# A change to a kernel

A Trainium2 kernel in Tile for eight cores. Each change is traced through the code before it is run; then its result is given, and at the end why.

## The inputs

From the reference program:

~~~python
kernel_name = 'mk_audio_tower_d2_tok_audfeat512_r4_5506f5'
~~~

The reference program's inputs, by name, type and shape, before any split over the cores:

~~~text
x: bfloat16 [64, 375, 128]
L0_tok_g1: bfloat16 [128]
L0_tok_b1: bfloat16 [128]
L0_tok_Wq: bfloat16 [4, 128, 128]
L0_tok_bq: bfloat16 [4, 128]
L0_tok_Wk: bfloat16 [4, 128, 128]
L0_tok_bk: bfloat16 [4, 128]
L0_tok_Wv: bfloat16 [4, 128, 128]
L0_tok_bv: bfloat16 [4, 128]
L0_tok_Wo: bfloat16 [512, 128]
L0_tok_bo: bfloat16 [128]
L0_tok_g2: bfloat16 [128]
L0_tok_b2: bfloat16 [128]
L0_tok_Wf: bfloat16 [128, 128]
L0_tok_bf: bfloat16 [128]
L0_attn_W: bfloat16 [128, 128]
L0_attn_b: bfloat16 [128]
L0_ffn_Ins_tk: bfloat16 [1, 16, 128]
L0_ffn_gate_w: bfloat16 [128, 8]
L0_ffn_expert_w: bfloat16 [8, 128, 128]
L0_ffn_expert_b: bfloat16 [8, 128]
L0_ffn_gamma_w: bfloat16 [8, 128]
L0_ffn_beta_w: bfloat16 [8, 128, 128]
L0_ffn_rmod_w: bfloat16 [128, 8]
L1_ffn_Wg: bfloat16 [128, 8]
L1_ffn_W1: bfloat16 [8, 128, 256]
L1_ffn_b1: bfloat16 [8, 256]
L1_ffn_W2: bfloat16 [8, 256, 128]
L1_ffn_b2: bfloat16 [8, 128]
~~~

## The kernel

This version passes the check below.

~~~python
import numpy as np
from concourse import mybir
import concourse.bass as bass
A = mybir.ActivationFunctionType
O = mybir.AluOpType
X = mybir.AxisListType.X
f32 = mybir.dt.float32
f16 = mybir.dt.float16
bf16 = mybir.dt.bfloat16
NB = 8
T = 247
P = 124
NF = 124
EPS = 1e-5
def input_shard_spec():
    return {"x": (("core_a", "core_b", "hbm"), None, None)}
def _tables():
    p = np.arange(P)
    f = np.arange(NF)
    dft = np.zeros((P, 2, 2, NF))
    icos = np.zeros((NF, 2, P))
    isin = np.zeros((NF, 2, P))
    wf = np.where(f == 0, 1.0, 2.0)
    for i in range(2):
        t = 2 * p + i
        ang = 2 * np.pi * np.outer(t, f) / T
        ok = (t < T).astype(np.float64)[:, None]
        dft[:, i, 0] = np.cos(ang) * ok / 16
        dft[:, i, 1] = np.sin(ang) * ok / 16
        icos[:, i] = (np.cos(ang) * wf[None, :]).T * 16 / T
        isin[:, i] = (np.sin(ang) * wf[None, :]).T * 16 / T
    c = np.cos(2 * np.pi * np.outer(f, f) / T)
    corr = c * wf[:, None]
    ctab = c * wf[None, :] / 7.0
    t32 = np.concatenate([dft.reshape(P, -1), corr, ctab], 1).astype(np.float32)
    t16 = np.concatenate([icos.reshape(NF, -1), isin.reshape(NF, -1)], 1).astype(np.float16)
    iota = np.broadcast_to((np.arange(64) + 1.0)[None, :, None], (P, 64, 8))
    iota = np.where(iota > 61, -5.0, iota).reshape(P, 512).astype(np.float16)
    jj = np.arange(128) % 64 + 1.0
    jj = np.where(jj > 61, -5.0, jj)
    blk = (np.arange(128)[:, None] // 8 == np.arange(8)[None, :]).astype(np.float64)
    eye = np.concatenate([np.eye(128), jj[:, None], np.zeros((128, 3)), blk], 1).astype(np.float32)
    return t32, t16, iota, eye
def kernel(tc, ins, outs):
    nc = tc.nc
    out = outs[0]
    V, S, G, TE = nc.vector, nc.scalar, nc.gpsimd, nc.tensor
    t32, t16, iota_np, eye = _tables()
    d_t32 = nc.inline_tensor(t32, name="tab32")
    d_t16 = nc.inline_tensor(t16, name="tab16")
    d_iota = nc.inline_tensor(iota_np, name="tabiota")
    d_eye = nc.inline_tensor(eye, name="tabeye")
    with (
        tc.tile_pool(name="const", bufs=1) as cp,
        tc.tile_pool(name="work", bufs=1) as wp,
        tc.psum_pool(name="ps", bufs=4) as pp,
        tc.tile_pool(name="dram", bufs=4, space=bass.MemoryType.DRAM) as dp,
    ):
        zcm = tc.tile_pool(name="prep", bufs=1)
        zp = zcm.__enter__()
        bank = ["psA", "psB"]
        def psum(shape, dt=f32, g=None):
            if g is None:
                bank.reverse()
                tag = bank[0]
            else:
                tag = "psA" if g == 0 else "psB"
            return pp.tile(shape, dt, name="ps", tag=tag)
        S.preload_act_table_set("natural_log_exp_and_others")
        xk = cp.tile([128, NB, 128], bf16, name="xk")
        xq = cp.tile([P, NB, 2, 128], bf16, name="xq")
        xin = ins["x"]
        I = {k[3:] if k.startswith("L0_") else k: ins[k][tuple(slice(None) for _ in ins[k].shape)] for k in ins}
        def load_x(h):
            bs = slice(4 * h, 4 * h + 4)
            nc.sync.dma_start(out=xk[:, bs, :], in_=xin[bs, :128, :].rearrange("b t d -> t b d"))
            nc.sync.dma_start(
                out=xq[:123, bs, :, :].rearrange("p b i d -> p b (i d)"),
                in_=xin[bs, 128:374, :].rearrange("b (p i) d -> p b (i d)", i=2),
            )
        def load(name, shape, ap, dt=bf16, eng=None):
            t = zp.tile(shape, dt, name="w_" + name)
            (eng or nc.sync).dma_start(out=t[:], in_=ap)
            return t
        wq = load("wq", [128, 4, 128], I["tok_Wq"].rearrange("h d e -> d h e"), eng=nc.scalar)
        load_x(0)
        wk = load("wk", [128, 4, 128], I["tok_Wk"].rearrange("h d e -> d h e"), eng=nc.scalar)
        nc.sync.dma_start(
            out=xq[123:124, :, :, :],
            in_=xin[:, 374:375, :].rearrange("b t d -> t b d").unsqueeze(2).broadcast_to([1, NB, 2, 128]),
        )
        idj = cp.tile([128, 140], f32, name="idj")
        nc.scalar.dma_start(out=idj[:], in_=d_eye[:])
        vrA = zp.tile([11, 128], bf16, name="vrA")
        row = lambda nm: I[nm].rearrange("(o d) -> o d", o=1)
        nc.sync.dma_start(out=vrA[0:1, :], in_=row("tok_g1"))
        nc.sync.dma_start(out=vrA[1:2, :], in_=row("tok_b1"))
        nc.sync.dma_start(out=vrA[2:6, :], in_=I["tok_bq"])
        wv = load("wv", [128, 4, 128], I["tok_Wv"].rearrange("h d e -> d h e"), eng=nc.scalar)
        nc.sync.dma_start(out=vrA[6:10, :], in_=I["tok_bv"])
        nc.sync.dma_start(out=vrA[10:11, :], in_=row("tok_bo"))
        wo = load("wo", [128, 4, 128], I["tok_Wo"].rearrange("(h e) d -> e h d", h=4), eng=nc.scalar)
        load_x(1)
        wf = load("wf", [128, 128], I["tok_Wf"][:, :])
        vrB = zp.tile([4, 128], bf16, name="vrB")
        for k, nm in enumerate(["tok_g2", "tok_b2", "tok_bf", "attn_b"]):
            nc.sync.dma_start(out=vrB[k : k + 1, :], in_=row(nm))
        ident32 = idj[:, 0:128]
        jcol = idj[:, 128:129]
        ident16 = cp.tile([128, 128], f16, name="ident16")
        identb = cp.tile([128, 128], bf16, name="identb")
        V.tensor_copy(identb[:], ident32)
        V.tensor_copy(ident16[:], ident32)
        ones16 = cp.tile([128, 128], f16, name="ones16")
        V.memset(ones16[:], 1.0)
        ones1 = cp.tile([1, 128], f32, name="ones1")
        V.memset(ones1[:], 1.0)
        negb = cp.tile([1, 128], bf16, name="negb")
        V.memset(negb[:], -1.0)
        zblk = cp.tile([128, 8, 8], f16, name="zblk")
        V.memset(zblk[:], 0.0)
        for j in range(8):
            V.memset(zblk[:, j, j : j + 1], 1.0)
        epsc = cp.tile([128, 1], f32, name="epsc")
        V.memset(epsc[:], EPS)
        fl = lambda t: t[:].rearrange("p a b -> p (a b)")
        def trans4(src):
            ps = psum([128, 4, 128], bf16)
            for h in range(4):
                TE.transpose(ps[:, h, :], src[:, h, :], identb[:])
            return ps
        pq = trans4(wq)
        pk = trans4(wk)
        pv = trans4(wv)
        vr32 = zp.tile([11, 128], f32, name="vr32")
        V.tensor_copy(vr32[:], vrA[:])
        ps = psum([128, 144])
        TE.transpose(ps[:, 0:11], vr32[:], ident32[:11, :11])
        TE.matmul(ps[:, 16:144], ident32[:11, 0:1].broadcast_to([11, 128]), vr32[:], start=True, stop=True)
        v32 = zp.tile([128, 11], f32, name="v32")
        V.tensor_copy(v32[:], ps[:, 0:11])
        gb32 = cp.tile([128, 128], f32, name="gb32")
        V.tensor_copy(gb32[:], ps[:, 16:144])
        g1c = v32[:, 0:1]
        gs = zp.tile([128, 1], f32, name="gs")
        V.tensor_scalar(out=gs[:], in0=g1c, scalar1=float(128 ** -0.5), scalar2=None, op0=O.mult)
        b1b = zp.tile([128, 1], bf16, name="b1b")
        V.tensor_copy(b1b[:], v32[:, 1:2])
        ps_u = psum([128, 16])
        for h in range(4):
            TE.matmul(ps_u[:, h : h + 1], wq[:, h, :], b1b[:], start=True, stop=True)
        for h in range(4):
            TE.matmul(ps_u[:, 4 + h : 5 + h], wv[:, h, :], b1b[:], start=True, stop=True)
        bqv = zp.tile([128, 8], f32, name="bqv")
        V.tensor_tensor(out=bqv[:], in0=ps_u[:, 0:8], in1=v32[:, 2:10], op=O.add)
        wkT32 = zp.tile([128, 4, 128], f32, name="wkT32")
        S.copy(wkT32[:], pk[:])
        wqc = zp.tile([128, 4, 128], f32, name="wqc")
        V.tensor_tensor(out=wqc[:], in0=pq[:], in1=gb32[:].unsqueeze(1).broadcast_to([128, 4, 128]), op=O.mult)
        V.tensor_tensor(out=wqc[:, :, 1:128], in0=wqc[:, :, 1:128], in1=wqc[:, :, 0:1].broadcast_to([128, 4, 127]), op=O.subtract)
        V.tensor_copy(wqc[:, :, 0:1], bqv[:, 0:4].unsqueeze(2))
        at_hi = cp.tile([128, 4, 128], f16, name="at_hi")
        at_lo = cp.tile([128, 4, 128], f16, name="at_lo")
        ps_a = psum([128, 4, 128])
        for h in range(4):
            TE.matmul(ps_a[:, h, :], wkT32[:, h, :], wqc[:, h, :], start=True, stop=True)
        S.activation(at_hi[:], ps_a[:], A.Copy, scale=gs[:])
        V.scalar_tensor_tensor(out=at_lo[:], in0=ps_a[:], scalar=gs[:], in1=at_hi[:], op0=O.mult, op1=O.subtract)
        wvT = zp.tile([128, 4, 128], bf16, name="wvT")
        S.copy(wvT[:], pv[:])
        vo_hi = cp.tile([128, 4, 128], f16, name="vo_hi")
        vo_lo = cp.tile([128, 4, 128], f16, name="vo_lo")
        ps_v = psum([128, 4, 128])
        for h in range(4):
            TE.matmul(ps_v[:, h, :], wvT[:, h, :], wo[:, h, :], start=True, stop=True)
        S.activation(vo_hi[:], ps_v[:], A.Copy, scale=g1c)
        V.scalar_tensor_tensor(out=vo_lo[:], in0=ps_v[:], scalar=g1c, in1=vo_hi[:], op0=O.mult, op1=O.subtract)
        bvh = zp.tile([128, 2, 4], bf16, name="bvh")
        V.tensor_copy(bvh[:, 0, :], bqv[:, 4:8])
        V.tensor_tensor(out=bvh[:, 1, :], in0=bqv[:, 4:8], in1=bvh[:, 0, :], op=O.subtract)
        s2 = zp.tile([11, 1], f32, name="s2")
        V.tensor_tensor(out=s2[:], in0=ident32[:11, 1:2], in1=ident32[:11, 10:11], op=O.add)
        ps_c = psum([1, 128])
        TE.matmul(ps_c[:], s2[:], vr32[:], start=True, stop=False)
        for k in range(2):
            for h in range(4):
                TE.matmul(ps_c[:], bvh[:, k, h : h + 1], wo[:, h, :], start=False, stop=(k == 1 and h == 3))
        crow = zp.tile([1, 128], f32, name="crow")
        S.copy(crow[:], ps_c[:])
        ps_c = psum([128, 128])
        TE.matmul(ps_c[:], ones1[:], crow[:], start=True, stop=True)
        crowB = cp.tile([128, 128], f32, name="crowB")
        S.copy(crowB[:], ps_c[:])
        W = {}
        def prep_b():
            vB32 = zp.tile([4, 128], f32, name="vB32")
            V.tensor_copy(vB32[:], vrB[:])
            ps = psum([128, 4])
            TE.transpose(ps[:], vB32[:], ident32[:4, :4])
            g2b2 = zp.tile([128, 4], f32, name="g2b2")
            V.tensor_copy(g2b2[:], ps[:])
            wff = zp.tile([128, 128], f32, name="wff")
            S.copy(wff[:], wf[:])
            L = zp.tile([128, 128], f32, name="Lf")
            V.tensor_scalar(out=L[:], in0=ident32, scalar1=g2b2[:, 0:1], scalar2=None, op0=O.mult)
            V.tensor_scalar(out=L[0:1, :], in0=L[0:1, :], scalar1=g2b2[0:1, 0:1], scalar2=None, op0=O.subtract)
            V.tensor_copy(L[:, 0:1], g2b2[:, 1:2])
            sel2 = zp.tile([4, 128], f32, name="sel2")
            V.memset(sel2[:], 0.0)
            V.tensor_copy(sel2[:, 0:1], ident32[:4, 2:3])
            ps = psum([128, 128])
            TE.matmul(ps[:], L[:], wff[:], start=True, stop=False)
            TE.matmul(ps[:], sel2[:], vB32[:], start=False, stop=True)
            W["wft"] = cp.tile([128, 128], f32, name="wft")
            V.tensor_copy(W["wft"][:], ps[:])
            aw = load("aw", [128, 128], I["attn_W"][:, :])
            ps = psum([128, 128])
            TE.matmul(ps[:], identb[:], aw[:], start=True, stop=False)
            TE.matmul(ps[:], negb[:], aw[0:1, :], start=False, stop=False)
            V.memset(sel2[:], 0.0)
            V.tensor_copy(sel2[:, 0:1], ident32[:4, 3:4])
            TE.matmul(ps[:], sel2[:], vB32[:], start=False, stop=True)
            W["aw32"] = cp.tile([128, 128], f32, name="aw32")
            V.tensor_copy(W["aw32"][:], ps[:])
        tab32 = cp.tile([P, 2 * 2 * NF + 2 * NF], f32, name="tab32")
        tab16 = cp.tile([P, 2, 2, P], f16, name="tab16")
        iota16 = cp.tile([P, 64, 8], f16, name="iota16")
        dft = tab32[:, 0 : 4 * NF].rearrange("p (i f) -> p i f", i=2)
        corrt = tab32[:, 4 * NF : 5 * NF]
        ctab = tab32[:, 5 * NF : 6 * NF]
        we = cp.tile([128, 8, 128], f16, name="we")
        gwt = cp.tile([128, 8], f16, name="gwt")
        wgt = cp.tile([128, 8], f16, name="wgt")
        w1t = cp.tile([128, 8, 256], f16, name="w1t")
        w2t = cp.tile([128, 8, 2, 128], f16, name="w2t")
        b2blk = cp.tile([64, 8, 128], f16, name="b2blk")
        def prep_c():
            nc.sync.dma_start(out=tab32[:], in_=d_t32[:])
            nc.sync.dma_start(out=tab16[:].rearrange("p a b c -> p (a b c)"), in_=d_t16[:])
            insk = load("insk", [16, 128], I["ffn_Ins_tk"][0, :, :])
            gmw = zp.tile([128, 16], bf16, name="gmw")
            nc.sync.dma_start(out=gmw[:, 8:16], in_=I["ffn_rmod_w"][:, :])
            gmr = load("gmr", [8, 128], I["ffn_gamma_w"])
            gw = load("gw", [128, 8], I["ffn_gate_w"][:, :])
            gw0 = load("gw0", [128, 8], I["ffn_gate_w"][0, :].partition_broadcast(128))
            ew = load("ew", [128, 8, 128], I["ffn_expert_w"].rearrange("e l d -> l e d"))
            ebr = load("ebr", [1, 8, 128], I["ffn_expert_b"].rearrange("(o e) d -> o e d", o=1))
            btw = load("btw", [128, 8, 128], I["ffn_beta_w"].rearrange("e h d -> h e d"))
            wg2 = load("wg2", [128, 8], I["L1_ffn_Wg"][:, :])
            wg20 = load("wg20", [128, 8], I["L1_ffn_Wg"][0, :].partition_broadcast(128))
            o16 = zp.tile([16, 1], bf16, name="o16")
            V.memset(o16[:], 1.0 / 16)
            e0 = zp.tile([1, 128], bf16, name="e0")
            V.memset(e0[:], 0.0)
            V.memset(e0[:, 0:1], 1.0)
            ps = psum([128, 8], bf16)
            TE.transpose(ps[:], gmr[:], identb[:8, :8])
            V.tensor_copy(gmw[:, 0:8], ps[:])
            ps_i = psum([128, 1])
            TE.matmul(ps_i[:], insk[:], o16[:], start=True, stop=True)
            im = zp.tile([128, 2], bf16, name="im")
            V.tensor_copy(im[:, 0:1], ps_i[:])
            V.tensor_tensor(out=im[:, 1:2], in0=ps_i[:], in1=im[:, 0:1], op=O.subtract)
            ps_g = psum([128, 16])
            for k in range(2):
                TE.matmul(ps_g[:], im[:, k : k + 1].broadcast_to([128, 128]), gmw[:], start=(k == 0), stop=(k == 1))
            gam = zp.tile([128, 16], f32, name="gam")
            V.tensor_copy(gam[:], ps_g[:])
            for q in range(2):
                es = slice(4 * q, 4 * q + 4)
                ps = psum([128, 4, 128])
                TE.matmul(ps[:], identb[:], ew[:, es, :], start=True, stop=False)
                TE.matmul(ps[:], negb[:], ew[0:1, es, :], start=False, stop=False)
                TE.matmul(ps[:], e0[:], ebr[:, es, :], start=False, stop=True)
                ps_b = psum([1, 4, 128])
                for k in range(2):
                    TE.matmul(ps_b[:], im[:, k : k + 1], btw[:, es, :], start=(k == 0), stop=(k == 1))
                V.tensor_tensor(out=we[:, es, :], in0=ps[:], in1=gam[:, es].unsqueeze(2).broadcast_to([128, 4, 128]), op=O.mult)
                V.tensor_tensor(out=we[0:1, es, :], in0=we[0:1, es, :], in1=ps_b[:], op=O.add)
            V.tensor_tensor(out=gwt[:], in0=gw[:], in1=gw0[:], op=O.subtract)
            V.tensor_copy(gwt[0:1, :], gam[0:1, 8:16])
            V.tensor_tensor(out=wgt[:], in0=wg2[:], in1=wg20[:], op=O.subtract)
        def prep_d():
            nc.sync.dma_start(out=iota16[:].rearrange("p a b -> p (a b)"), in_=d_iota[:])
            w1 = load("w1", [128, 8, 256], I["L1_ffn_W1"].rearrange("e h f -> h e f"))
            w10 = load("w10", [128, 8, 256], I["L1_ffn_W1"][:, 0, :].partition_broadcast(128))
            b1r = load("b1r", [1, 8, 256], I["L1_ffn_b1"].rearrange("(o e) f -> o e f", o=1))
            w2 = load("w2", [128, 8, 2, 128], I["L1_ffn_W2"].rearrange("e (t f) h -> f e t h", t=2))
            b2t = zp.tile([64, 128], bf16, name="b2t")
            nc.sync.dma_start(out=b2t[:], in_=I["L1_ffn_b2"].unsqueeze(0).broadcast_to([8, 8, 128]))
            G.tensor_tensor(out=w1t[:], in0=w1[:], in1=w10[:], op=O.subtract)
            G.tensor_copy(w1t[0:1, :, :], b1r[:])
            G.tensor_copy(w2t[:], w2[:])
            G.tensor_tensor(out=b2blk[:], in0=b2t[:].unsqueeze(1).broadcast_to([64, 8, 128]), in1=idj[:64, 132:140].unsqueeze(2).broadcast_to([64, 8, 128]), op=O.mult)
        osb = []
        for u in range(NB // 2):
            t = cp.tile([128, 2, 2, 128], bf16, name=f"osb{u}")
            G.memset(t[96:128, :, :, :], 0.0)
            osb.append(t)
        def ln_stats(srcs, n, parts, name, u):
            st = wp.tile([128, n, 6], f32, name="st_" + name, tag=f"st{u}")
            mv = wp.tile([128, n, 2], f32, name="mv_" + name, tag=f"mv{u}")
            for j, s in enumerate(srcs):
                V.bn_stats(out=st[:parts[j], j, :], in_=s)
            for j, s in enumerate(srcs):
                V.bn_aggr(out=mv[:parts[j], j, :], in_=st[:parts[j], j, :])
            rs = wp.tile([128, n], f32, name="rs_" + name, tag=f"rs{u}")
            lv = wp.tile([128, n], f32, name="lv_" + name, tag=f"lv{u}")
            pm = min(parts)
            if pm == max(parts):
                grp = [(slice(0, n), pm)]
            else:
                k = parts.index(pm)
                grp = [(slice(0, k), parts[0]), (slice(k, n), pm)]
            for sl, p_ in grp:
                S.activation(lv[:p_, sl], mv[:p_, sl, 1], A.Ln, bias=epsc[:p_, :])
            for sl, p_ in grp:
                S.activation(rs[:p_, sl], lv[:p_, sl], A.Exp, scale=-0.5)
            return mv, rs
        def apply(eng, o, i, mv, rs, j, p_):
            eng.tensor_scalar(out=o, in0=i, scalar1=mv[:p_, j, 0:1], scalar2=rs[:p_, j : j + 1], op0=O.subtract, op1=O.mult)
        def shift(mv, rs, n, p_, u, k=0):
            nb = wp.tile([128, n], f32, name="nb", tag=f"nb{k}{u}")
            V.scalar_tensor_tensor(out=nb[:p_, :], in0=mv[:p_, k : k + n, 0], scalar=-1.0, in1=rs[:p_, k : k + n], op0=O.mult, op1=O.mult)
            return nb
        def applyS(o, i, nb, rs, j, k, p_):
            S.activation(o, i, A.Identity, bias=nb[:p_, j : j + 1], scale=rs[:p_, k + j : k + j + 1])
        NP = NB // 2
        h4s, x5s = {}, {}
        pg = cp.tile([P, 2, NB, 8], f32, name="pg")
        tiles = [(b, i) for b in range(2) for i in range(2)]
        c4 = lambda t: t[:].rearrange("p a b -> p (a b)")
        def front(u):
            bs = [2 * u, 2 * u + 1]
            def wt(shape, dt, name, tag=None):
                return wp.tile(shape, dt, name=f"{name}{u}", tag=f"{tag or name}_{u}")
            def ft(name):
                return wp.tile([P, 4, 128], f32, name=f"{name}{u}", tag=f"F{u}", bufs=3)
            mv, rs = ln_stats([xk[:, b, :] for b in bs] + [xq[:, bs[b], i, :] for b, i in tiles], 6, [128] * 2 + [P] * 4, "x", u)
            yield
            xkh = wt([128, 2, 128], f16, "xkh")
            xqh = wt([P, 4, 128], f16, "xqh", "x16")
            xg = ft("xg")
            for j in range(2):
                apply(V, xkh[:, j, :], xk[:, bs[j], :], mv, rs, j, 128)
            for j, (b, i) in enumerate(tiles):
                apply(G if j % 2 else V, xg[:, j, :], xq[:, bs[b], i, :], mv, rs, 2 + j, P)
            S.copy(xqh[:], xg[:])
            G.memset(xqh[:, :, 0:1], 1.0)
            yield
            pT = psum([128, 2 * 128 + 4 * P], f16, g=grp[u])
            for j in range(2):
                TE.transpose(pT[:, j * 128 : j * 128 + 128], xkh[:, j, :], ident16[:])
            for j in range(4):
                TE.transpose(pT[:, 256 + j * P : 256 + (j + 1) * P], xqh[:, j, :], ident16[:P, :P])
            xT = wt([128, 2 * 128 + 4 * P], f16, "xT", "k3")
            S.copy(xT[:], pT[:])
            G.tensor_tensor(out=xg[:], in0=xg[:], in1=gb32[:P, :].unsqueeze(1).broadcast_to([P, 4, 128]), op=O.mult)
            G.tensor_tensor(out=xg[:], in0=xg[:], in1=crowB[:P, :].unsqueeze(1).broadcast_to([P, 4, 128]), op=O.add)
            yield
            xkT = xT[:, 0:256]
            xqT = xT[:, 256:].rearrange("p (b t) -> p b t", b=2)
            KT = wt([128, 4, 2, 128], f16, "KT", "k1")
            for hp in range(2):
                ps = psum([128, 2, 256], g=grp[u])
                for h2_ in range(2):
                    h = 2 * hp + h2_
                    TE.matmul(ps[:, h2_, :], at_hi[:, h, :], xkT, start=True, stop=False)
                    TE.matmul(ps[:, h2_, :], at_lo[:, h, :], xkT, start=False, stop=True)
                S.copy(KT[:, 2 * hp : 2 * hp + 2, :, :].rearrange("p a b c -> p (a b c)"), c4(ps))
            yield
            Vs = wt([128, 2, 512], f16, "Vs", "k2")
            nm = wt([P, 4, 4], bf16, "nm")
            for b in range(2):
                for i in range(2):
                    j = 2 * b + i
                    ps = psum([P, 4, 128], g=grp[u])
                    TE.matmul(ps[:], xqT[:, b, i * P : i * P + P], KT[:, :, b, :], start=True, stop=True)
                    V.tensor_reduce(out=nm[:, j, :], in_=ps[:], op=O.max, axis=X, negate=True)
                ps = psum([128, 512], g=grp[u])
                TE.matmul(ps[:], xkT[:, b * 128 : b * 128 + 128], fl(vo_hi), start=True, stop=False)
                TE.matmul(ps[:], xkT[:, b * 128 : b * 128 + 128], fl(vo_lo), start=False, stop=True)
                S.copy(Vs[:, b, :], ps[:])
                yield
            ER = wt([128, 2, 8, 2 * P], f16, "ER", "big")
            E = ER[:, 0].rearrange("p (b h) q -> p b h q", b=2)
            rB = ER[:, 1].rearrange("p (b h) q -> p b h q", b=2)
            for b in range(2):
                for hp in range(2):
                    ps = psum([128, 2, 2 * P], g=grp[u])
                    for h2_ in range(2):
                        h = 2 * hp + h2_
                        TE.matmul(ps[:, h2_, :], KT[:, h, b, :], xqT[:, b, :], start=True, stop=False, skip_group_check=True)
                        for i in range(2):
                            TE.matmul(
                                ps[:, h2_, i * P : i * P + P],
                                nm[:, 2 * b + i, h : h + 1].broadcast_to([P, 128]),
                                identb[:P, :P], start=False, stop=(i == 1), skip_group_check=True,
                            )
                    S.activation(E[:, b, 2 * hp : 2 * hp + 2, :], ps[:], A.Exp)
                yield
            for b in range(2):
                for hp in range(2):
                    ps = psum([128, 2, 2 * P], g=grp[u])
                    TE.matmul(ps[:], ones16[:], E[:, b, 2 * hp : 2 * hp + 2, :], start=True, stop=True)
                    lT = wp.tile([128, 2, 2 * P], f32, name="lT", tag=f"lT{u % 2}")
                    S.activation(lT[:], ps[:], A.Ln)
                    S.activation(rB[:, b, 2 * hp : 2 * hp + 2, :], lT[:], A.Exp, scale=-1.0)
                V.tensor_tensor(out=E[:, b, :, :], in0=E[:, b, :, :], in1=rB[:, b, :, :], op=O.mult)
            yield
            psz = psum([P, 4, 128], g=grp[u])
            for j, (b, i) in enumerate(tiles):
                for h in range(4):
                    TE.matmul(psz[:, j, :], E[:, b, h, i * P : i * P + P], Vs[:, b, h * 128 : h * 128 + 128], start=(h == 0), stop=(h == 3))
            zp_ = ft("zp")
            V.tensor_tensor(out=zp_[:], in0=psz[:], in1=xg[:], op=O.add)
            yield
            mv, rs = ln_stats([zp_[:, j, :] for j in range(4)], 4, [P] * 4, "z", u)
            z = ft("z")
            nb = wt([P, 4], f32, "nbz")
            V.scalar_tensor_tensor(out=nb[:], in0=mv[:P, :, 0], scalar=-1.0, in1=rs[:P, :], op0=O.mult, op1=O.mult)
            yield
            for j in range(4):
                S.activation(z[:, j, :], zp_[:, j, :], A.Identity, bias=nb[:, j : j + 1], scale=rs[:P, j : j + 1])
            G.memset(z[:, :, 0:1], 1.0)
            yield
            pT = psum([128, 4 * P], g=grp[u])
            for j in range(4):
                TE.transpose(pT[:, j * P : j * P + P], z[:, j, :], ident32[:P, :P])
            zT = wt([128, 4, P], f32, "zT", "k1")
            S.copy(c4(zT), pT[:])
            psh = psum([P, 4, 128], g=grp[u])
            for j in range(4):
                TE.matmul(psh[:, j, :], zT[:, j, :], W["wft"][:], start=True, stop=True)
            h = ft("h")
            S.copy(h[:], psh[:])
            yield
            mv, rs = ln_stats([h[:, j, :] for j in range(4)], 4, [P] * 4, "a", u)
            yield
            x2 = ft("x2")
            for j in range(4):
                apply(G if j % 2 else V, x2[:, j, :], h[:, j, :], mv, rs, j, P)
            hx = ft("hx")
            G.tensor_tensor(out=hx[:], in0=h[:], in1=x2[:], op=O.add)
            G.memset(x2[:, :, 0:1], 1.0)
            yield
            psf = psum([128, 2, 2 * NF], g=grp[u])
            for b in range(2):
                for i in range(2):
                    TE.matmul(psf[:, b, :], x2[:, 2 * b + i, :], dft[:, i, :], start=(i == 0), stop=(i == 1))
            xf = wt([128, 2, 2, NF], f32, "xf", "k2")
            S.copy(xf[:].rearrange("p a b c -> p a (b c)"), psf[:])
            yield
            psq = psum([NF, 2, 2, 128], g=grp[u])
            for b in range(2):
                for c in range(2):
                    TE.matmul(psq[:, b, c, :], xf[:, b, c, :], W["aw32"][:], start=True, stop=True)
            pw = wt([NF, 2], f32, "pw")
            mm = wt([NF, 2], f32, "mm")
            psc = psum([NF, 2, NF], g=grp[u])
            for b in range(2):
                junk = wp.tile([NF, 256], f16, name="junk")
                S.activation(junk[:], psq[:, b, :, :], A.Square, accum_out=pw[:, b : b + 1])
                TE.matmul(psc[:, b, :], pw[:, b : b + 1].broadcast_to([NF, NF]), corrt, start=True, stop=True)
            yield
            sq = wt([NF, 2, 2, 128], f16, "sq")
            for b in range(2):
                t8 = wp.tile([NF, 8], f32, name="t8", bufs=2)
                V.max(out=t8[:], in_=psc[:, b, :])
                junk2 = wp.tile([NF, NF], f32, name="junk2")
                V.scalar_tensor_tensor(out=junk2[:], in0=psc[:, b, :], scalar=t8[:, 3:4], in1=ctab, op0=O.is_ge, op1=O.mult, accum_out=mm[:, b : b + 1])
                S.activation(sq[:, b, :, :], psq[:, b, :, :], A.Copy, scale=mm[:, b : b + 1])
            yield
            pc = psum([P, 4, 128], g=grp[u])
            for j, (b, i) in enumerate(tiles):
                for c in range(2):
                    TE.matmul(pc[:, j, :], tab16[:, c, i, :], sq[:, b, c, :], start=(c == 0), stop=(c == 1))
            h2 = ft("h2")
            V.tensor_tensor(out=h2[:], in0=pc[:], in1=hx[:], op=O.add)
            yield
            mv, rs = ln_stats([h2[:, j, :] for j in range(4)], 4, [P] * 4, "b", u)
            yield
            x3 = wt([P, 4, 128], f16, "x3", "x16")
            nb = shift(mv, rs, 4, P, u)
            for j in range(4):
                if j:
                    apply(G if j % 2 else V, x3[:, j, :], h2[:, j, :], mv, rs, j, P)
                else:
                    applyS(x3[:, j, :], h2[:, j, :], nb, rs, j, 0, P)
            G.memset(x3[:, :, 0:1], 1.0)
            yield
            pT = psum([128, 4, P], f16, g=grp[u])
            for j in range(4):
                TE.transpose(pT[:, j, :], x3[:, j, :], ident16[:P, :P])
            x3T = wt([128, 4, P], f16, "x3T", "k3")
            S.copy(c4(x3T), c4(pT))
            psl = psum([P, 4, 8], g=grp[u])
            for j in range(4):
                TE.matmul(psl[:, j, :], x3T[:, j, :], gwt[:], start=True, stop=True)
            yield
            t84 = wt([P, 4, 8], f32, "t84")
            for j in range(4):
                V.max(out=t84[:, j, :], in_=psl[:, j, :])
            lg = wt([P, 4, 8], f32, "lg")
            V.tensor_tensor(out=lg[:], in0=psl[:], in1=t84[:, :, 0:1].broadcast_to([P, 4, 8]), op=O.subtract)
            mk = wt([P, 4, 8], f32, "mk")
            V.tensor_tensor(out=mk[:], in0=psl[:], in1=t84[:, :, 1:2].broadcast_to([P, 4, 8]), op=O.is_ge)
            ex = wt([P, 4, 8], f32, "ex")
            S.activation(ex[:], lg[:], A.Exp)
            yield
            sm = wt([P, 4], f32, "sm")
            V.tensor_reduce(out=sm[:], in_=ex[:], op=O.add, axis=X)
            V.reciprocal(sm[:], sm[:])
            V.tensor_tensor(out=ex[:], in0=ex[:], in1=mk[:], op=O.mult)
            cb = wt([P, 4, 8], f32, "cb")
            V.tensor_tensor(out=cb[:], in0=ex[:], in1=sm[:].unsqueeze(2).broadcast_to([P, 4, 8]), op=O.mult)
            psb = psum([8, 4, P], g=grp[u])
            for j in range(4):
                TE.transpose(psb[:, j, :], cb[:, j, :], ident32[:P, :P])
            cT = wt([8, 4 * P], f16, "cT")
            S.copy(cT[:], psb[:].rearrange("p a b -> p (a b)"))
            yield
            cB = wt([128, 8, 4 * P], f16, "cB", "big")
            x3f = x3T[:].rearrange("p j q -> p (j q)")
            for q in range(4):
                for e in (2 * q, 2 * q + 1):
                    ps = psum([128, 4 * P], g=grp[u])
                    TE.matmul(ps[:], ident16[:8, e : e + 1].broadcast_to([8, 128]), cT[:], start=True, stop=True)
                    S.copy(cB[:, e, :], ps[:])
                cq = cB[:, 2 * q : 2 * q + 2, :]
                V.tensor_tensor(out=cq, in0=x3f.unsqueeze(1).broadcast_to([128, 2, 4 * P]), in1=cq, op=O.mult)
                if q == 1:
                    yield
            yield
            pse = psum([P, 4, 128], g=grp[u])
            for j in range(4):
                for e in range(8):
                    TE.matmul(pse[:, j, :], cB[:, e, j * P : j * P + P], we[:, e, :], start=(e == 0), stop=(e == 7))
            h3 = ft("h3")
            V.tensor_tensor(out=h3[:], in0=pse[:], in1=h2[:], op=O.add)
            yield
            mv, rs = ln_stats([h3[:, j, :] for j in range(4)], 4, [P] * 4, "c", u)
            yield
            x4 = wt([P, 4, 128], f16, "x4", "x16")
            nb = shift(mv, rs, 4, P, u)
            for j in range(4):
                if j:
                    apply(G if j % 2 else V, x4[:, j, :], h3[:, j, :], mv, rs, j, P)
                else:
                    applyS(x4[:, j, :], h3[:, j, :], nb, rs, j, 0, P)
            yield
            pT = psum([128, 4, P], f16, g=grp[u])
            for j in range(4):
                TE.transpose(pT[:, j, :], x4[:, j, :], ident16[:P, :P])
            x4T = wt([128, 2, 2 * P], f16, "x4T", "k3")
            S.copy(c4(x4T), c4(pT))
            yield
            E4 = wt([P, 2, 2, 2 * P], f16, "E4", "k1")
            nm4 = wt([P, 4], bf16, "nm4")
            for b in range(2):
                ps = psum([P, 2, 2 * P], g=grp[u])
                for i in range(2):
                    TE.matmul(ps[:, i, :], x4T[:, b, i * P : i * P + P], x4T[:, b, :], start=(i == 0), stop=False, skip_group_check=True)
                V.tensor_reduce(out=nm4[:, 2 * b : 2 * b + 2], in_=ps[:, :, 0:T], op=O.max, axis=X, negate=True)
                for i in range(2):
                    for s in range(2):
                        TE.matmul(
                            ps[:, i, s * P : s * P + P],
                            nm4[:, 2 * b + s : 2 * b + s + 1].broadcast_to([P, P]),
                            identb[:P, :P], start=False, stop=(s == 1), skip_group_check=True,
                        )
                S.activation(E4[:, b, :, :], ps[:], A.Exp)
            yield
            psa = psum([P, 4, 128], g=grp[u])
            psm = psum([P, 4], g=grp[u])
            for j, (b, s) in enumerate(tiles):
                for i in range(2):
                    n = P if i == 0 else P - 1
                    e = E4[:n, b, i, s * P : s * P + P]
                    TE.matmul(psa[:, j, :], e, x4[:n, 2 * b + i, :], start=(i == 0), stop=(i == 1))
            for j, (b, s) in enumerate(tiles):
                for i in range(2):
                    n = P if i == 0 else P - 1
                    e = E4[:n, b, i, s * P : s * P + P]
                    TE.matmul(psm[:, j : j + 1], e, ones16[:n, 0:1], start=(i == 0), stop=(i == 1))
            r4 = wt([P, 4], f32, "r4")
            V.reciprocal(r4[:], psm[:])
            h4 = wt([P, 4, 128], f32, "h4")
            for j in range(4):
                V.scalar_tensor_tensor(out=h4[:, j, :], in0=psa[:, j, :], scalar=r4[:, j : j + 1], in1=h3[:, j, :], op0=O.mult, op1=O.add)
            yield
            mv, rs = ln_stats([h4[:, j, :] for j in range(4)], 4, [P] * 4, "d", u)
            yield
            x5 = wt([P, 4, 128], f16, "x5")
            nb = shift(mv, rs, 4, P, u)
            for j in range(4):
                if j:
                    apply(G if j % 2 else V, x5[:, j, :], h4[:, j, :], mv, rs, j, P)
                else:
                    applyS(x5[:, j, :], h4[:, j, :], nb, rs, j, 0, P)
            G.memset(x5[:, :, 0:1], 1.0)
            yield
            pT = psum([128, 4, P], f16, g=grp[u])
            for j in range(4):
                TE.transpose(pT[:, j, :], x5[:, j, :], ident16[:P, :P])
            x5T = wt([128, 4, P], f16, "x5T", "k3")
            S.copy(c4(x5T), c4(pT))
            psl = psum([P, 4, 8], g=grp[u])
            for j in range(4):
                TE.matmul(psl[:, j, :], x5T[:, j, :], wgt[:], start=True, stop=True)
            yield
            mx = wt([P, 4], f32, "mx")
            V.tensor_reduce(out=mx[:], in_=psl[:], op=O.max, axis=X)
            lg = wt([P, 4, 8], f32, "lg5", "lg")
            V.tensor_tensor(out=lg[:], in0=psl[:], in1=mx[:].unsqueeze(2).broadcast_to([P, 4, 8]), op=O.subtract)
            S.activation(lg[:], lg[:], A.Exp)
            yield
            sm = wt([P, 4], f32, "sm5", "sm")
            V.tensor_reduce(out=sm[:], in_=lg[:], op=O.add, axis=X)
            V.reciprocal(sm[:], sm[:])
            b0 = 2 * u
            V.tensor_tensor(
                out=pg[:, :, b0 : b0 + 2, :].rearrange("p i b e -> p b i e"),
                in0=lg[:].rearrange("p (b i) e -> p b i e", b=2),
                in1=sm[:].rearrange("p (b i) -> p b i", b=2).unsqueeze(3).broadcast_to([P, 2, 2, 8]), op=O.mult)
            h4s[u], x5s[u] = h4, x5
            yield
        def select(us):
            R = 16 * len(us)
            b0, nb = 2 * us[0], 2 * len(us)
            rows_ = slice(b0, b0 + nb)
            ps = psum([R, 2 * P], g=grp[us[0]])
            for i in range(2):
                TE.transpose(ps[:, i * P : i * P + P], pg[:, i, rows_, :].rearrange("p b e -> p (b e)"), ident32[:P, :P])
            pT = lp.tile([R, 2 * P], f32, name="pTs", tag=f"pTs{len(us)}")
            S.copy(pT[:], ps[:])
            wk_ = lp.tile([R, T], f32, name="wksel", tag=f"wksel{len(us)}")
            t8 = lp.tile([R, 8], f32, name="t8sel", tag=f"t8sel{len(us)}")
            cur = pT[:, 0:T]
            for r in range(8):
                V.max(out=t8[:], in_=cur)
                if r < 7:
                    V.match_replace(out=wk_[:], in_to_replace=t8[:], in_values=cur, imm_value=-1.0)
                    cur = wk_[:]
            mk = lp.tile([R, T], f32, name="mksel", tag=f"mksel{len(us)}")
            V.tensor_scalar(out=mk[:], in0=pT[:, 0:T], scalar1=t8[:, 4:5], scalar2=None, op0=O.is_ge)
            cs = lp.tile([R, T], f32, name="cssel", tag=f"cssel{len(us)}")
            V.tensor_tensor_scan(out=cs[:], data0=mk[:], data1=mk[:], initial=0.0, op0=O.add, op1=O.bypass)
            pos = lp.tile([R, 2 * P], f32, name="possel", tag=f"possel{len(us)}")
            V.memset(pos[:, T : T + 1], 0.0)
            V.tensor_tensor(out=pos[:, 0:T], in0=cs[:], in1=mk[:], op=O.mult)
            pos16 = lp.tile([R, 2 * P], f16, name="pos16", tag=f"pos16{len(us)}")
            V.tensor_copy(pos16[:], pos[:])
            posD = dp.tile([R, 2 * P], f16, name="posD")
            nc.sync.dma_start(out=posD[:], in_=pos16[:])
            posB = {}
            for k, u in enumerate(us):
                t = lp.tile([128, 2, 4, 2 * P], f16, name="posB", bufs=4)
                for e2 in range(2):
                    last[0] = nc.sync.dma_start(
                        out=t[64 * e2 : 64 * e2 + 64, :, :, :].rearrange("p b e q -> p (b e) q"),
                        in_=posD[16 * k + e2 : 16 * k + 16 : 2, :].partition_broadcast(64))
                posB[u] = t
            ps = psum([P, 2, R], g=grp[us[0]])
            for i in range(2):
                TE.transpose(ps[:, i, :], pos[:, i * P : i * P + P], ident32[:R, :R])
            posT = lp.tile([P, 2, nb, 8], f16, name="posT", tag=f"posT{len(us)}")
            V.tensor_copy(posT[:].rearrange("p a b c -> p a (b c)"), ps[:])
            p16 = lp.tile([P, 2, nb, 8], f16, name="p16", tag=f"p16{len(us)}")
            G.tensor_copy(p16[:], pg[:, :, rows_, :])
            gm = lp.tile([R, 2 * P], f16, name="gmsel", tag=f"gmsel{len(us)}")
            V.memset(gm[:, T : T + 1], 0.0)
            V.tensor_tensor(out=gm[:, 0:T], in0=mk[:], in1=pT[:, 0:T], op=O.mult)
            return posT, p16, gm, posB, b0
        def back(u, posT, p16, gm, posB, b0):
            x5, h4 = x5s[u], h4s[u]
            R = gm.shape[0]
            sel = lp.tile([P, 2, 2, 64, 8], f16, name="sel", bufs=2)
            selT = lp.tile([128, 2, 4, 2 * P], f16, name="selT", bufs=2)
            exT = lp.tile([128, 2, 8, 64], f16, name="exT", bufs=2)
            gcol = lp.tile([128, 2, 4], f32, name="gcol", bufs=2)
            for b in range(2):
                lb = 2 * u + b - b0
                for i in range(2):
                    V.tensor_tensor(out=sel[:, b, i, :, :], in0=posT[:, i, lb, :].unsqueeze(1).broadcast_to([P, 64, 8]), in1=iota16[:], op=O.is_equal)
                ps = psum([128, 8, 64], g=bgrp[u])
                for i in range(2):
                    TE.matmul(ps[:], x5[:, 2 * b + i, :], sel[:, b, i, :, :].rearrange("p j e -> p e j"), start=(i == 0), stop=(i == 1))
                S.copy(exT[:, b, :, :], ps[:])
                psg = psum([128, 4], g=bgrp[u])
                for ep in range(4):
                    for e2 in range(2):
                        e = 2 * ep + e2
                        for i in range(2):
                            TE.matmul(psg[64 * e2 : 64 * e2 + 64, ep : ep + 1], sel[:, b, i, :, e], p16[:, i, lb, e : e + 1], start=(i == 0), stop=(i == 1))
                V.tensor_copy(gcol[:, b, :], psg[:])
                for ep in range(4):
                    V.tensor_scalar(out=selT[:, b, ep, :], in0=posB[u][:, b, ep, :], scalar1=jcol, scalar2=gcol[:, b, ep : ep + 1], op0=O.is_equal, op1=O.mult)
            hm = lp.tile([128, 16, 2, 64], f16, name="hm", bufs=2)
            for q in range(4):
                ps = psum([128, 4, 2, 64], g=bgrp[u])
                for k in range(4):
                    e, ft = (4 * q + k) // 2, k % 2
                    TE.matmul(ps[:, k, :, :], w1t[:, e, ft * 128 : ft * 128 + 128], exT[:, :, e, :], start=True, stop=True)
                S.activation(hm[:, 4 * q : 4 * q + 4, :, :], ps[:], A.Gelu)
            pso = psum([P, 4, 128], g=bgrp[u])
            for b in range(2):
                lb = 2 * u + b - b0
                ps = psum([128, 4, 128], g=bgrp[u])
                for ep in range(4):
                    for e2 in range(2):
                        e = 2 * ep + e2
                        for ft in range(2):
                            TE.matmul(ps[64 * e2 : 64 * e2 + 64, ep, :], hm[:, 2 * e + ft, b, :], w2t[:, e, ft, :], start=(ft == 0), stop=(ft == 1))
                og = lp.tile([128, 4, 128], f16, name="og", bufs=2)
                S.copy(og[:], ps[:])
                for i in range(2):
                    j = 2 * b + i
                    for ep in range(4):
                        TE.matmul(pso[:, j, :], selT[:, b, ep, i * P : i * P + P], og[:, ep, :], start=(ep == 0), stop=False)
                    TE.matmul(pso[:, j, :], gm[:, i * P : i * P + P], b2blk[:R, lb, :], start=False, stop=True)
            V.tensor_tensor(out=osb[u][:P, :, :, :].rearrange("p b i d -> p (b i) d"), in0=pso[:], in1=h4[:], op=O.add)
        pid = nc.sync.partition_id()
        every = [nc.dram_tensor(f"every{u}", [8, 128, 512], bf16) for u in range(NP)]
        def gather(u):
            ev = every[u]
            with tc.collective(replica_groups=[list(range(8))], shared_outs=[ev[:]], sems=1) as cc:
                (recv,) = cc.sems
                inc = cc.remote_dma_broadcast_einops(ev[:], osb[u][:].rearrange("p b i d -> p (b i d)"), remote_sem=recv, repeat="R p f -> S R p f")
                cc.wait_inc(recv, inc if isinstance(inc, int) else 16, acquire=[ev[:]])
        def store(us, after):
            with tc.issue_after(after), tc.If(pid == 0):
                for lb in [2 * u + b for u in us for b in range(2)]:
                    b, ev = lb % 2, every[lb // 2]
                    orow = out[lb : 64 : 8, :, :]
                    nc.sync.dma_start(out=orow[:, 0:246, :].rearrange("r (p i) d -> p r (i d)", i=2), in_=ev[:, :123, 256 * b : 256 * b + 256].rearrange("r p f -> p r f"))
                    nc.sync.dma_start(out=orow[:, 246:247, :].rearrange("r t d -> t r d"), in_=ev[:, 123:124, 256 * b : 256 * b + 128].rearrange("r p f -> p r f"))
        grp = bgrp = {0: 0, 1: 1, 2: 0, 3: 1}
        OFF = 3
        sels = {}
        prep = {3: prep_b, 9: prep_c, 14: prep_d}
        last = [None]
        lcm = None
        live = {u: front(u) for u in range(NP)}
        step = 0
        while live:
            for u in list(live):
                if step >= OFF * u and next(live[u], 0) == 0:
                    del live[u]
            step += 1
            if step in prep:
                prep.pop(step)()
            if step == 15:
                zcm.__exit__(None, None, None)
                lcm = tc.tile_pool(name="late", bufs=1, reuse_waits="tile")
                lp = lcm.__enter__()
            if lcm is not None and sorted(live) == [2, 3] and 0 not in sels:
                sels[0] = select([0, 1])
        sels[1] = select([2, 3])
        for u in range(NP):
            back(u, *sels[u // 2])
            gather(u)
        for us in ([0, 1], [2], [3]):
            store(us, last[0].ins)
        lcm.__exit__(None, None, None)
~~~

## The check

Each version is built for the chip and then run in the instruction-level simulator with its race detector on. The run must end, and the outputs must be finite and agree with the reference within bounds. A version can fail by a data race, a semaphore race, a deadlock, NaN or inf, wrong values, a read of memory that it has not written, or a refusal by the build. The simulator fills memory that was never written with NaN and refuses most reads of bytes that still belong to an earlier tile. Tile gives a tile its slot at its first write; tiles of one tag take their slots in the order in which the code first writes them, while other ready work may be reordered; a deadlock over slots is found when the kernel is built.

## Change 1, to the kernel above

~~~diff
--- before.py
+++ after.py
@@ -672,17 +672,20 @@
             V.memset(gm[:, T : T + 1], 0.0)
             V.tensor_tensor(out=gm[:, 0:T], in0=mk[:], in1=pT[:, 0:T], op=O.mult)
             return posT, p16, gm, posB, b0
-        def back(u, posT, p16, gm, posB, b0):
-            x5, h4 = x5s[u], h4s[u]
-            R = gm.shape[0]
-            sel = lp.tile([P, 2, 2, 64, 8], f16, name="sel", bufs=2)
-            selT = lp.tile([128, 2, 4, 2 * P], f16, name="selT", bufs=2)
-            exT = lp.tile([128, 2, 8, 64], f16, name="exT", bufs=2)
-            gcol = lp.tile([128, 2, 4], f32, name="gcol", bufs=2)
+        def masks(u, posT, p16, gm, posB, b0, eng):
+            sel = lp.tile([P, 2, 2, 64, 8], f16, name="sel", bufs=SB)
             for b in range(2):
                 lb = 2 * u + b - b0
                 for i in range(2):
-                    V.tensor_tensor(out=sel[:, b, i, :, :], in0=posT[:, i, lb, :].unsqueeze(1).broadcast_to([P, 64, 8]), in1=iota16[:], op=O.is_equal)
+                    eng.tensor_tensor(out=sel[:, b, i, :, :], in0=posT[:, i, lb, :].unsqueeze(1).broadcast_to([P, 64, 8]), in1=iota16[:], op=O.is_equal)
+            return sel
+        def pick(u, posT, p16, gm, posB, b0, sel, eng):
+            x5 = x5s[u]
+            exT = lp.tile([128, 2, 8, 64], f16, name="exT", bufs=3)
+            gcol = lp.tile([128, 2, 4], f32, name="gcol", bufs=4)
+            selT = posB[u]
+            for b in range(2):
+                lb = 2 * u + b - b0
                 ps = psum([128, 8, 64], g=bgrp[u])
                 for i in range(2):
                     TE.matmul(ps[:], x5[:, 2 * b + i, :], sel[:, b, i, :, :].rearrange("p j e -> p e j"), start=(i == 0), stop=(i == 1))
@@ -693,9 +696,12 @@
                         e = 2 * ep + e2
                         for i in range(2):
                             TE.matmul(psg[64 * e2 : 64 * e2 + 64, ep : ep + 1], sel[:, b, i, :, e], p16[:, i, lb, e : e + 1], start=(i == 0), stop=(i == 1))
-                V.tensor_copy(gcol[:, b, :], psg[:])
+                S.copy(gcol[:, b, :], psg[:])
                 for ep in range(4):
-                    V.tensor_scalar(out=selT[:, b, ep, :], in0=posB[u][:, b, ep, :], scalar1=jcol, scalar2=gcol[:, b, ep : ep + 1], op0=O.is_equal, op1=O.mult)
+                    eng.tensor_scalar(out=selT[:, b, ep, :], in0=posB[u][:, b, ep, :], scalar1=jcol, scalar2=gcol[:, b, ep : ep + 1], op0=O.is_equal, op1=O.mult)
+            return exT, selT
+        def back(u, posT, p16, gm, posB, b0, exT, selT):
+            R = gm.shape[0]
             hm = lp.tile([128, 16, 2, 64], f16, name="hm", bufs=2)
             for q in range(4):
                 ps = psum([128, 4, 2, 64], g=bgrp[u])
@@ -719,7 +725,9 @@
                     for ep in range(4):
                         TE.matmul(pso[:, j, :], selT[:, b, ep, i * P : i * P + P], og[:, ep, :], start=(ep == 0), stop=False)
                     TE.matmul(pso[:, j, :], gm[:, i * P : i * P + P], b2blk[:R, lb, :], start=False, stop=True)
-            V.tensor_tensor(out=osb[u][:P, :, :, :].rearrange("p b i d -> p (b i) d"), in0=pso[:], in1=h4[:], op=O.add)
+            return pso
+        def finish_(u, pso):
+            V.tensor_tensor(out=osb[u][:P, :, :, :].rearrange("p b i d -> p (b i) d"), in0=pso[:], in1=h4s[u][:], op=O.add)
         pid = nc.sync.partition_id()
         every = [nc.dram_tensor(f"every{u}", [8, 128, 512], bf16) for u in range(NP)]
         def gather(u):
@@ -737,6 +745,8 @@
                     nc.sync.dma_start(out=orow[:, 246:247, :].rearrange("r t d -> t r d"), in_=ev[:, 123:124, 256 * b : 256 * b + 128].rearrange("r p f -> p r f"))
         grp = bgrp = {0: 0, 1: 1, 2: 0, 3: 1}
         OFF = 3
+        SB = 4
+        ms = {}
         sels = {}
         prep = {3: prep_b, 9: prep_c, 14: prep_d}
         last = [None]
@@ -756,9 +766,20 @@
                 lp = lcm.__enter__()
             if lcm is not None and sorted(live) == [2, 3] and 0 not in sels:
                 sels[0] = select([0, 1])
+                for u in (0, 1):
+                    ms[u] = masks(u, *sels[0], V)
         sels[1] = select([2, 3])
-        for u in range(NP):
-            back(u, *sels[u // 2])
+        psos = {}
+        for u in (0, 1):
+            ex = pick(u, *sels[0], ms[u], G)
+            psos[u] = back(u, *sels[0], *ex)
+        for u in (0, 1):
+            finish_(u, psos[u])
+            gather(u)
+        ms = {u: masks(u, *sels[1], V) for u in (2, 3)}
+        exs = {u: pick(u, *sels[1], ms[u], V) for u in (2, 3)}
+        for u in (2, 3):
+            finish_(u, back(u, *sels[1], *exs[u]))
             gather(u)
         for us in ([0, 1], [2], [3]):
             store(us, last[0].ins)
~~~

### Trace

1. The diff, in order.
- `masks` is new: it allocates `sel` with `bufs=SB` (was 2) and does the four `is_equal` comparisons per u on `eng`.
- `pick` is new: `exT` bufs 2 to 3, `gcol` 2 to 4; tag `selT` disappears and `selT = posB[u]` makes the mask in place. PSUM tiles `ps` and `psg` per b remain.
- The copy `psg` to `gcol` moves from V to S; the selT `tensor_scalar` moves to `eng`.
- `back` takes `exT, selT` and returns `pso`; `finish_` adds h4 into `osb[u]`.
- `SB = 4`, `ms = {}` are set before the loop.
- The driver: masks for 0 and 1 inside the front loop; pick/back for 0, 1 with G; finish and gather 0, 1; masks, picks, backs, finishes and gathers for 2, 3 with V.

2. Names and arguments. `sels[0]` is the 5-tuple `posT, p16, gm, posB, b0`. `masks(u, *sels[0], V)` gives 7 arguments to 7 parameters. `pick(u, *sels[0], ms[u], G)` gives 8 to 8. `back(u, *sels[0], *ex)` gives 6 plus 2, matching `exT, selT`. `SB` is assigned before `while live`, and `lp` at step 15, before the `select` guarded by `lcm is not None`. `back` no longer uses x5 or h4: pick reads `x5s[u]`, finish_ reads `h4s[u][:]`. Both are set by `h4s[u], x5s[u] = h4, x5` at the end of front(u), before picks run. `ms` is rebound only after picks 0 and 1 used it.

3. Does `masks` in the loop read something unwritten? It reads `posT`, filled by `V.tensor_copy(posT[:]...)` in select, and `iota16`, loaded by prep_d at step 14. Local b index: u=0 gives lb 0,1; u=1 gives 2,3 with b0=0; for u=2, b0=4 gives 0,1; u=3 gives 2,3. posT has nb=4. The four (b, i) writes fill all of `[P, 2, 2, 64, 8]`. Closed.

4. In-place mask. Old: out `selT`, in0 `posB[u][:, b, ep, :]`. New: both are the same slice of one tile. Is the position needed again afterwards? posB appears only in this line; each (b, ep) slice is visited once per u. The 2 × 4 slices of 248 columns cover the tile, so back reads masks only. Shape and dtype of posB, `[128, 2, 4, 2 * P]` f16, equal the old selT. Values 0/1 times gcol in f16 are as before.

5. Does in-place execution corrupt on V? The Trainium skill's VectorE page warns that a 2-port mode breaks partially overlapping source and destination. Here the overlap is exact: port 1 reads and writes its own half at the same addresses, and every element is read before its own result is written. On G each core works on its 16 partitions of the same slice. The fill `nc.sync.dma_start(out=t[64 * e2 : ...])` writes both halves; the read after it is a tracked dependency on the same tile. `last[0]` still names the final fill of select([2,3]), used only to queue the stores. Closed.

6. Operand legality. G's `tensor_scalar` has posB, `jcol` (f32, SBUF from idj) and `gcol` (f32, SBUF): no PSUM operand, so GpSimd's lack of a PSUM port is not met. Two [P,1] scalars share f32. The kernel already runs a two-pointer `tensor_scalar` on G in `apply`, with subtract/mult; `is_equal` on G is new, and the Trainium skill does not say whether it is barred. `S.copy(gcol[:, b, :], psg[:])` reads f32 PSUM and writes f32 SBUF, legal for ScalarE; psg is written in full, 64-row halves e2=0,1 by four columns. It has to precede the G/V scalar read across engines, which Tile's tracking orders.

7. PSUM slots. psA and psB have four slots each. u=0 uses psA, u=1 psB. pick(0) takes ps, psg, ps, psg; each drains through S. back(0) takes four `ps` drained by Gelu, then ps and `pso`, then another ps. pso(0) stays live until finish_(0), one slot of psA; pso(1) one slot of psB. Does something written later in psA need pso(0) to go while finish_(0) waits on it? finish_(0) needs only pso(0) and h4. back(1) is on psB. pick(2) comes after finish_(0), and three slots serve it anyway. No cycle. Accumulation groups are unchanged inside each bank.

8. Bufs=1 tags with `len(us)` = 2: posT, p16, gm, each written a second time by select([2, 3]) before picks 0/1 read the first copies in code. posT#1 is now read by masks(0), masks(1) inside the loop, earlier than select([2,3]): it frees sooner. p16#1 is read by the psg matmuls of pick 0 and 1; they need sel (ready), x5 (ready) and PSUM.

9. Can p16#2's `G.tensor_copy(p16...)` stand in front of pick(0)'s G ops and block? p16#2 needs a slot after pick(1)'s psg matmuls. Those do not need the G mask ops: psg in pick comes from sel and p16. psB slots for pick(1) are freed by S copies, not by G. So even a G queue held at that copy would be released. gm#2 needs the gm matmuls of back(0), back(1), which need selT from G, hence after p16#2; neither needs gm#2. On V, `V.memset(gm...)` for gm#2 held in place would block finish_ of 0 and 1 only, and back(0)/back(1) finish without V: pick uses S and G there, hm uses S, og uses S. No cycle. The select ps behind posT#2 holds one psA slot until masks 0/1 complete, on V earlier.

10. Late tags. sel: four tiles, four slots, no reuse. posB: four of four. gcol: four of four. exT: u=3 takes u=0's slot after back(0)'s w1t matmuls, which are earlier. hm and og: two slots, used in order; hm(2) follows back(0). Closed.

11. Space, per partition, padded to 32 B. Change: sel +8192, selT −7936, exT +2048, gcol +64, net +2368. Const pool: 36512. Work: 27520 per u by four = 110080, plus lT 3968, junk 512, t8 64, junk2 512 = 115136. Late: select tiles 6272, posB 15872, sel 16384, exT 6144, gcol 128, hm 8192, og 2048 = 55040. Total 206688, against about 212992 (208 KiB). It fits with some 6 KB left; prep is smaller than late and is closed before it.

12. Late memory over freed prep: sel(0) now gets written during fronts 2 and 3. It may lie over w1 or w10, still read by prep_d's G ops. The pool's `reuse_waits="tile"` asks for waits on those tiles, and those G ops depend on loads only, so the wait ends.

13. Gathers. gather(0) follows finish_(0), which writes `osb[0][:P]`; rows 124 to 127 come from `G.memset(t[96:128...])`. Each gather keeps its own `every[u]` and its own `sems=1` block, in the order 0, 1, 2, 3 on every core. No G work except tracked ops is placed between; u=2,3 use V. Stores read `every[u]` after `acquire=[ev[:]]`. Nothing in the semaphore lines changed.

14. Weighing. No fault was found. The riskiest new access is the in-place `selT = posB[u]` mask, closed by step 4: one visit per slice and no later read of positions. Residual doubts are `is_equal` on G in the build and the scheduler's handling of the held p16/gm slots, for which step 9 shows no cycle. The forecast is a pass.

Verdict before the run: it passes the check (chance of passing: 82 in 100).

### Result

The version passed the check.

## Why change 1 passed

A near version was refused by the build:

~~~text
AssertionError: tensor_tensor on nc.gpsimd: is_equal with in0 dt.float16, in1 dt.float16 and out dt.float16 has no Pool-engine datapath: with a floating-point out the Pool engine runs only pow, or add, subtract and mult on floating-point inputs (neuron-cc: NCC_IBIR766 "the Pool engine only supports pow/add/subtract/mult for float TensorTensor", or NCC_IXCG966 / NCC_IXCG083 when in0 is a 32- or 64-bit integer); use nc.vector.tensor_tensor
~~~

From that version to this one:

~~~diff
--- before.py
+++ after.py
@@ -682,7 +682,7 @@
         def pick(u, posT, p16, gm, posB, b0, sel, eng):
             x5 = x5s[u]
-            exT = lp.tile([128, 2, 8, 64], f16, name="exT", bufs=2)
+            exT = lp.tile([128, 2, 8, 64], f16, name="exT", bufs=3)
             gcol = lp.tile([128, 2, 4], f32, name="gcol", bufs=4)
-            selT = lp.tile([128, 2, 4, 2 * P], f16, name="selT", bufs=SB)
+            selT = posB[u]
             for b in range(2):
                 lb = 2 * u + b - b0
@@ -768,5 +768,5 @@
                 sels[0] = select([0, 1])
                 for u in (0, 1):
-                    ms[u] = masks(u, *sels[0], G)
+                    ms[u] = masks(u, *sels[0], V)
         sels[1] = select([2, 3])
         psos = {}
~~~

The change gives the Pool engine equality work, so the easiest break is an operation that Pool cannot run. `masks` issues a `tensor_tensor` with `op=O.is_equal`, f16 inputs and an f16 output. The call `ms[u] = masks(u, *sels[0], V)` keeps it on VectorE, where the kernel before the change already ran it.

The near version differs there by `masks(u, *sels[0], G)`, and the build refused exactly that instruction. By the message, with a floating-point output a Pool `tensor_tensor` runs only pow, or add, subtract and mult on floating-point inputs. The rule comes from the message. The kernel's other `G.tensor_tensor` calls are subtract, mult and add.

The rule as printed covers `tensor_tensor`. `pick(u, *sels[0], ms[u], G)` puts `is_equal` on Pool through `eng.tensor_scalar`, and this build accepted it. Its inputs are all in SBUF: `posB`, `jcol` and `gcol`, which `S.copy` has moved out of PSUM, where the Trainium skill gives GpSimd no access.

Writing the mask over `posB[u]` is sound because each (b, ep) slice is read once, by the instruction that overwrites it, and `back` wants only the mask.

On a chip. No chip run of this version is shown, and a pass in the simulator leaves that open.

The trace in hindsight. The forecast was right. Step 6 came nearest, testing Pool legality, but only for `tensor_scalar`; no step asked whether the `tensor_tensor` in `masks` could run on Pool or noted that V avoids it. The pass settles step 6's doubt for the build. Step 9 is false at "So even a G queue held at that copy would be released": p16#2 waits for pick(1)'s psg matmuls, which follow back(0)'s `pso` matmuls in TensorE code order, and those need selT from G behind that copy. Held in code order this is a cycle; other ready work going ahead avoids it. Step 14 repeats that there is no cycle. The earlier kernel likewise wrote `V.memset(gm...)` before the V selT work. Step 9's "would block finish_ of 0 and 1 only" is also false: in code order the masks, picks and `finish_` of 2 and 3 stand on V behind that memset too. Step 8's "before picks 0/1 read the first copies" holds for p16 alone: `masks` reads posT#1 ahead of `select([2, 3])`, and `back` reads gm#1. Step 11's totals recount to 2368 and 206688.

To carry over. When a change passes the engine as an argument, check each operation at each call site: a float `is_equal` is refused on Pool as `tensor_tensor`, while the `tensor_scalar` form here built.
